# A change to a kernel

A Trainium2 kernel in raw Bass. Each change is traced through the code before it is run; then its result is given, and at the end why.

## The inputs

The reference program's inputs, by name, type and shape:

~~~text
x: float32 [4, 512, 512]
ctx_2048: float32 [4, 1601, 512]
g_xattn: float32 [1]
g_ffn: float32 [1]
L0_ffn_w_gate: float32 [512, 2048]
L0_ffn_w_up: float32 [512, 2048]
L0_ffn_w_down: float32 [2048, 512]
~~~

## The kernel

This version passes the check below. Parts that the changes do not touch are left out, as marked.

~~~python
from contextlib import ExitStack
import concourse.bass as bass
from concourse import mybir
F32 = mybir.dt.float32
F32R = mybir.dt.float32r
BF16 = mybir.dt.bfloat16
F16 = mybir.dt.float16
U32 = mybir.dt.uint32
ALU = mybir.AluOpType
ACT = mybir.ActivationFunctionType
AX = mybir.AxisListType
P = 128
HEADS = 16
HD = 32
EPS = 1e-5
MASKED = -1e30
S_BANKS = 2
M_BANKS = 3
P_RING = 8
def gated_cross_attention_ffn(nc, x, ctx_kv, g_xattn, g_ffn, w_gate, w_up, w_down, out):
    B, SQ, D = x.shape
    SK = ctx_kv.shape[1]
    INNER = w_gate.shape[1]
    QT = SQ // P
    HG = P // HD
    G = D // P
    UNITS = B * G
    KT = -(-SK // P)
    KLAST = SK - (KT - 1) * P
    SHIFT = SK - SQ
    SKP = SK + SK % 2
    SCALE = float(HD) ** -0.5
    VW = HD + 1
    def q_start(kt):
        return max(0, (P * kt - SHIFT) // 2 * 2)
    def key_rows(kt):
        return KLAST if kt == KT - 1 else P
    MASKW = P + 2
    def diagonal(kt):
        c0 = P * kt - SHIFT
        if c0 + P <= 0:
            return None
        if c0 < 0:
            return 1 - c0, MASKW - (1 - c0)
        return 0, min(MASKW, SQ - q_start(kt))
    def max_chunks(t):
        end = SHIFT + P * t + P + 1
        end += end % 2
        cuts = list(range(0, end, 512)) + [end]
        if cuts[-2] > end - P:
            cuts[-2] = end - P
        return [(a, b - a) for a, b in zip(cuts, cuts[1:])]
    CHUNKS = [(t, a, w) for t in range(QT) for a, w in max_chunks(t)]
    NCH = len(CHUNKS)
    PER_T = [len(max_chunks(t)) for t in range(QT)]
    EXPS = 2 * KT
    GROUPS = -(-KT // 4)
    TG = GROUPS + 1
    STACK_DMAS = 2 * 3 * 2
    SCAN = G * INNER // 8
# ... lines 61 to 63 left out
    with ExitStack() as outer:
        def sem(name):
            return outer.enter_context(nc.semaphore(name))
        def keep(name, shape, dt=F32):
            return outer.enter_context(nc.sbuf_tensor(name, shape, dt))
        x_sb = keep("x_sb", [P, UNITS, QT, P])
        ident = keep("ident", [P, P])
        gates = keep("gates", [P, 2])
        tanhs = keep("tanhs", [P, 2])
        stats = keep("stats", [P, QT, 6])
        mv = keep("mv", [P, QT, 2])
        var = keep("var", [P, QT])
        root = keep("root", [P, QT])
        tmp_s = keep("tmp_s", [P, QT])
        mean = keep("mean", [P, B, QT])
        rstd = keep("rstd", [P, B, QT])
        w_raw = keep("w_raw", [P, 3, SCAN])
        inv_scale = keep("inv_scale", [P, 3])
        w_scale = keep("w_scale", [P, 3])
        w_loaded = [sem(f"w_loaded{i}") for i in range(3)]
        ln_chain = sem("ln_chain")
        rstd_ready = sem("rstd_ready")
        gates_loaded = sem("gates_loaded")
        tanh_ready = sem("tanh_ready")
        x_loaded = [sem("x_loaded_first"), sem("x_loaded_rest")]
        sp_passed = sem("sp_passed")
        pool_passed = sem("pool_passed")
        dve_passed = sem("dve_passed")
        NORM_LINKS = 14
        def norm_stats(dve, turn, b):
            done = [NORM_LINKS * turn]
            v, y, t = (w[:, :] for w in (var, root, tmp_s))
            def link(ins):
                ins.then_inc(ln_chain, 1)
                done[0] += 1
                dve.wait_ge(ln_chain, done[0])
            for n in range(QT):
                xs = x_sb[:, :, n, :].rearrange("p (b g) d -> p b g d", b=B)[:, b]
                last = dve.bn_stats(stats[:, n, :], xs)
            link(last)
            dve.sem_inc(dve_passed, 1)
            for n in range(QT):
                last = dve.bn_aggr(mv[:, n, :], stats[:, n, :])
            link(last)
            dve.tensor_copy(mean[:, b, :], mv[:, :, 0])
            link(dve.tensor_scalar(v, mv[:, :, 1], EPS, None, ALU.add))
            link(dve.reciprocal(t, v))
            link(dve.tensor_scalar(t.bitcast(U32), t.bitcast(U32), 1, None, ALU.logical_shift_right))
            link(dve.tensor_scalar(y, t, 0.97 * 2.0 ** 63.5, None, ALU.mult))
            for step in range(3):
                link(dve.tensor_tensor(t, y, y, ALU.mult))
                link(dve.scalar_tensor_tensor(t, t, -0.5, v, ALU.mult, ALU.mult))
                if step < 2:
                    link(dve.scalar_tensor_tensor(y, t, 1.5, y, ALU.add, ALU.mult))
            dve.scalar_tensor_tensor(rstd[:, b, :], t, 1.5, y, ALU.add, ALU.mult).then_inc(rstd_ready, 1)
        JB = INNER // SQ
        M = 4
        PIECES = 6 * JB
        ORDER = [(0, 0), (0, 1), *((j - k // 2, k) for j in range(1, JB) for k in range(3)), (JB - 1, 2)]
        w_rest = sem("w_rest")
        def load_piece(sp, q):
            j, kind, half = *ORDER[q // 2], q % 2
            if q >= 3:
                sp.wait_ge(w_rest, q - 2)
            dst = w_raw[:, q % 3, :].rearrange("p (a n) -> p a n", a=2)
            if kind < 2:
                w = (w_gate, w_up)[kind].rearrange("(c p) n -> p c n", p=P)
                src = w[:, 2 * half:2 * half + 2, SQ * j:SQ * j + SQ]
            else:
                src = w_down[SQ * j:SQ * j + SQ, :].rearrange("(p m) d -> p m d", m=M)[:, 2 * half:2 * half + 2, :]
            sp.dma_start(dst, src).then_inc(w_loaded[q % 3], 16)
        with ExitStack() as ctx:
            def sb(name, shape, dt=F32):
                return ctx.enter_context(nc.sbuf_tensor(name, shape, dt))
            def pb(name, shape, dt=F32):
                return ctx.enter_context(nc.psum_tensor(name, shape, dt))
# ... lines 140 to 144 left out
            qT_lo = sb("qT_lo", [P, SQ], F32R)
            k_stack = sb("k_stack", [3 * HD + 1, 4 * 2, SKP], F32R)
            q_stack = sb("q_stack", [3 * HD + 1, 4 * 2, SQ], F32R)
            xq = sb("xq", [P, 2, QT, P])
            probs = sb("probs", [P, P_RING, SQ])
# ... lines 150 to 170 left out
            ones_row = sem("ones_row")
# ... lines 172 to 180 left out
            scan_read = sem("scan_read")
# ... lines 182 to 195 left out
            x_added = sem("x_added")
            block = ctx.enter_context(nc.Block())
            LOOPS = UNITS // 2 - 1
            def all_periods(eng, period):
                period(0, 0, True, 2)
                with eng.Fori(0, LOOPS) as it:
                    for c in range(1, 4):
                        period(it, c, True, 2)
                    period(it + 1, 0, True, 2)
                for c in range(1, 4):
                    period(LOOPS, c, False, 3 - c)
            CUTS = [0, 2, 4, 5, 8, 11, 14, 17, 19, 21, 23, 24, 25, 26]
            def chunks_at(p, c, kt, left):
                if isinstance(p, int) and p == 0:
                    return [(1 + i // (2 * NCH), 1 + i // (2 * NCH), i % (2 * NCH)) for i in range(4 * kt, 4 * kt + 4)]
                return [(p + 2, (c + 2) % 4, i) for i in range(CUTS[kt], CUTS[kt + 1])] if left == 2 else []
            def score_bank(kt, hh, left):
                return ps_s[hh] if left == 2 or (kt + left) % 2 == 1 else ps_max[hh]
            START_BANKS = [ps_t, ps_m, ps_s[0], ps_s[1], ps_t]
            START_CHUNKS = {14: 0, 17: 1, 20: 2, 22: 3, 24: 4}
            def turn_bank(v, i):
                return START_BANKS[i] if isinstance(v, int) and v < 2 else ps_t
            def max_reads_before(p, i):
                n = 2 * NCH
                last = i - M_BANKS if i >= M_BANKS else (n - 1 - (n - 1 - i) % M_BANKS) - n
                return n * p + last + 1 + M_BANKS
            TURN_STEPS = {0: {8: 0, 10: 1, 12: 2}, 1: {1: 3, 3: 4}}
            def join_step(p):
                return 7 if isinstance(p, int) and p == 0 else 0
            def row_steps(p):
                return (9, 10) if isinstance(p, int) and p == 0 else (4, 5)
            @block.sync
            def _(sp):
                for i, g in enumerate((g_xattn, g_ffn)):
                    sp.dma_start(gates[:, i:i + 1], g.rearrange("(a n) -> a n", a=1).partition_broadcast(P)
                                 ).then_inc(gates_loaded, 16)
                def load_kv(b, g, par):
                    src = ctx_v[b, g]
                    sp.dma_start(kv_sb[:, par, 0:KT - 1, :],
                                 src[0:(KT - 1) * P, :].rearrange("(t p) d -> p t d", p=P)
                                 ).then_inc(kv_loaded[par], 16)
                    sp.dma_start(kv_sb[0:KLAST, par, KT - 1, :], src[(KT - 1) * P:SK, :]
                                 ).then_inc(kv_loaded[par], 16)
                def load_x(b):
                    for g in range(G):
                        sp.dma_start(x_sb[:, b * G + g, :, :], x_v[:, b, g]).then_inc(x_loaded[min(b, 1)], 16)
                def scan_weights(n):
                    if not (isinstance(n, int) and n == 0):
                        sp.wait_ge(scan_read, 3 * n)
                        sp.sem_inc(sp_passed, 1)
                    for i, w in enumerate((w_gate, w_up, w_down)):
                        src = w.rearrange("a n -> (a n)").rearrange("(p n k) -> n p k", p=P, k=SCAN)
                        sp.dma_start(w_raw[:, i, :], src[n]).then_inc(scan_loaded, 16)
                def fill_stacks(v, par, r):
                    if not (isinstance(v, int) and v < 2):
                        sp.wait_ge(s_ready, EXPS * (2 * (v - 2) + r + 1))
                    for done, stack, parts in ((TG - 1, k_stack, (kT_hi, kT_hi, kT_lo)),
                                               (TG, q_stack, (qT_hi, qT_lo, qT_hi))):
                        sp.wait_ge(lo_ready, TG * v + done)
                        for j in (2 * r, 2 * r + 1):
                            for n, part in enumerate(parts):
                                sp.dma_start(stack[HD * n:HD * n + HD, 4 * par + j, :].bitcast(F32),
                                             part[HD * j:HD * j + HD, :].bitcast(F32)
                                             ).then_inc(stack_loaded[2 * par + r], 16)
                def free_kv(v):
                    sp.wait_ge(t_ready, TG * v + GROUPS)
                    sp.sem_inc(sp_passed, 1)
                    sp.wait_ge(v_ready, 2 * (v + 1))
                    sp.sem_inc(sp_passed, 1)
                load_kv(0, 0, 0)
                load_x(0)
# ... lines 267 to 273 left out
                fill_stacks(1, 1, 0)
                def period(it, c, more, left):
                    par, r = c // 2, c % 2
                    u = 2 * it + par
                    if r == 0 and (more or c == 0):
                        fill_stacks(u + 1, 1 - par, 1)
                    if c == 1:
                        scan_weights(it)
                    if r == 1 and more:
                        free_kv(u + 1)
                        if c == 1:
                            load_kv((it + 1) // 2, 2 * ((it + 1) % 2) + 1, 1)
                        else:
                            load_kv(((it + 2) // 2) % B, 2 * ((it + 2) % 2), 0)
                        fill_stacks(u + 2, par, 0)
                all_periods(sp, period)
                sp.wait_ge(scan_read, 24)
                for q in range(3):
                    load_piece(sp, q)
                sp.wait_ge(kv_loaded[0], 32 * (UNITS // 2 + 1))
            @block.gpsimd
            def _(pool):
                pool.memset(ident[:, :], 0.0)
                pool.memset(ident_b[:, :], 0.0)
                pool.memset(kT_hi[:, SK:SKP].bitcast(F32), 0.0)
                pool.memset(kT_lo[:, SK:SKP].bitcast(F32), 0.0)
                pool.memset(mask_k[:, :], 0.0)
                pool.memset(mask_q[:, :], 0.0).then_inc(consts_zero, 1)
                pool.wait_ge(consts_zero, 1)
                for m in (ident, ident_b):
                    pool.affine_select(out=m[:, :], in_=m[:, :], compare_op=ALU.not_equal, fill=1.0,
                                       base=0, pattern=[[-1, P]], channel_multiplier=1)
                pool.affine_select(out=mask_k[:, :], in_=mask_k[:, :], compare_op=ALU.is_gt, fill=MASKED,
                                   base=0, pattern=[[1, MASKW]], channel_multiplier=-1)
                pool.affine_select(out=mask_q[:, :], in_=mask_q[:, :], compare_op=ALU.is_gt, fill=MASKED,
                                   base=0, pattern=[[-1, P]], channel_multiplier=1).then_inc(consts_ready, 1)
                pool.memset(v_ones[:, :, :, :, :], 1.0)
                pool.memset(oT[:, :, :], 0.0).then_inc(consts_zero, 1)
                def copy_v(v, loads, par):
                    pool.wait_ge(kv_loaded[par], 32 * loads)
                    if not (isinstance(v, int) and v < 2):
                        pool.wait_ge(pv_done, 2 * EXPS * (v - 1) + P_RING)
                    pool.sem_inc(pool_passed, 1)
                    pool.tensor_copy(v_ones[:, par, 0:KT - 1, :, 0:HD],
                                     kv_sb[:, par, 0:KT - 1, :].rearrange("p t (h d) -> p t h d", h=HG)
                                     ).then_inc(v_ready, 1)
                    pool.tensor_copy(v_ones[0:KLAST, par, KT - 1, :, 0:HD],
                                     kv_sb[0:KLAST, par, KT - 1, :].rearrange("p (h d) -> p h d", h=HG)
                                     ).then_inc(v_ready, 1)
                pool.wait_ge(consts_zero, 2)
                copy_v(0, 1, 0)
                def period(it, c, more, left):
                    par = c // 2
                    if c == 0 or (c == 2 and more):
                        copy_v(2 * it + par + 1, it + 1 + par, 1 - par)
                all_periods(pool, period)
                pool.wait_ge(amax_ready, 1)
                pool.partition_all_reduce(amax_all[:, :], amax[:, :], P, bass.bass_isa.ReduceOp.max
                                          ).then_inc(amax_shared, 1)
            @block.scalar
            def _(act):
                act.sem_inc(exp_done, S_BANKS)
                act.sem_inc(o_copied, 1)
                act.wait_ge(gates_loaded, 32)
                act.activation(tanhs[:, :], gates[:, :], ACT.Tanh).then_inc(tanh_ready, 1)
                def round_hi(v, i):
                    act.wait_ge(t_ready, TG * v + i + 1)
                    if i < GROUPS:
                        w = min(512, SK - 512 * i)
                        act.activation(kT_hi[:, 512 * i:512 * i + w], turn_bank(v, i)[:, 0:w], ACT.Copy).then_inc(hi_ready, 1)
                    else:
                        act.activation(qT_hi[:, :], turn_bank(v, i)[:, :], ACT.Copy).then_inc(hi_ready, 1)
                def copy_row(p, c, hh):
                    act.wait_ge(row_ready, 2 * p + hh + 1)
                    act.activation(q_stack[3 * HD:3 * HD + 1, 2 * c + hh, :], ps_m[3 * HD:3 * HD + 1, :],
                                   ACT.Copy).then_inc(row_copied, 1)
                def copy_o(p, c):
                    act.wait_ge(pv_done, EXPS * (p + 1) + P_RING)
                    act.wait_ge(ot_ready, p + 1)
                    act.activation(oT[:, c % 2, :], ps_o[0:64 + VW, :], ACT.Copy).then_inc(o_copied, 1)
                for i in range(TG):
                    round_hi(0, i)
                for i in (0, 1):
                    act.wait_ge(stack_loaded[i], 16 * STACK_DMAS)
                for i in range(TG):
                    round_hi(1, i)
                for hh in range(2):
                    copy_row(0, 0, hh)
                def period(it, c, more, left):
                    p = 4 * it + c
                    u = 2 * it + c // 2
                    for kt in range(KT):
                        K, w = key_rows(kt), SQ - q_start(kt)
                        for hh in range(2):
                            e = 2 * kt + hh
                            act.wait_ge(s_ready, EXPS * p + e + 1)
                            act.wait_ge(pv_done, EXPS * p + e + 1)
                            act.activation(probs[0:K, (EXPS * c + e) % P_RING, 0:w], score_bank(kt, hh, left)[0:K, 0:w],
                                           ACT.Exp, scale=SCALE).then_inc(exp_done, 1)
                        if kt == 0:
                            if not (isinstance(p, int) and p == 0):
                                copy_o(p - 1, (c + 3) % 4)
                        if more and kt in TURN_STEPS[c % 2]:
                            if TURN_STEPS[c % 2][kt] == 0:
                                for r in range(2):
                                    act.wait_ge(stack_loaded[2 * (1 - c // 2) + r],
                                                16 * STACK_DMAS * (it + 1 + c // 2))
                            round_hi(u + 2, TURN_STEPS[c % 2][kt])
                        if left and kt in row_steps(p):
                            copy_row(p + 1, (c + 1) % 4, row_steps(p).index(kt))
                all_periods(act, period)
                copy_o(4 * LOOPS + 3, 3)
            @block.vector
            def _(dve):
                dve.sem_inc(max_read, M_BANKS)
                dve.memset(ps_o[:, :], 0.0)
                dve.memset(k_stack[3 * HD:3 * HD + 1, :, :].bitcast(F32), 1.0).then_inc(ones_row, 1)
                def unit_norms(turn, b):
                    dve.wait_ge(rstd_ready, turn + 1)
                    for dst, src in ((mean_u, mean), (rstd_u, rstd)):
                        dve.tensor_copy(
                            dst[:, :, :].rearrange("p (b g) t -> p b g t", b=B)[:, b],
                            src[:, b, :].unsqueeze(1).to_broadcast([P, G, QT])
                            ).then_inc(unit_stats, 1)
                def norm_q(v, par, tiles):
                    for t in tiles:
                        last = dve.tensor_scalar(xq[:, par, t, :], x_sb[:, v, t, :], mean_u[:, v, t:t + 1],
                                                 rstd_u[:, v, t:t + 1], ALU.subtract, ALU.mult)
                    if QT - 1 in tiles:
                        last.then_inc(xq_ready, 1)
                def rest_lo(v, i):
                    dve.wait_ge(hi_ready, TG * v + i + 1)
                    if i < GROUPS:
                        s = slice(512 * i, min(SK, 512 * i + 512))
                        dve.tensor_tensor(kT_lo[:, s], turn_bank(v, i)[:, 0:s.stop - s.start], kT_hi[:, s].bitcast(F32),
                                          ALU.subtract).then_inc(lo_ready, 1)
                    else:
                        dve.tensor_tensor(qT_lo[:, :], turn_bank(v, i)[:, :], qT_hi[:, :].bitcast(F32),
                                          ALU.subtract).then_inc(lo_ready, 1)
                def read_max(p, c, i):
                    hh, n = i // NCH, i % NCH
                    dve.wait_ge(max_scored, 2 * NCH * p + i + 1)
                    dve.tensor_reduce(max_part[:, c % 2, hh, n:n + 1], ps_max[i % M_BANKS][:, 0:CHUNKS[n][2]],
                                      AX.X, ALU.max).then_inc(max_read, 1)
                def join_max(p, c):
                    dve.wait_ge(max_read, 2 * NCH * (p + 1) + M_BANKS)
                    n, t = PER_T[0], PER_T.index(PER_T[-1])
                    dve.tensor_reduce(neg_max[:, c % 2, :, 0:t],
                                      max_part[:, c % 2, :, 0:n * t].rearrange("p h (t n) -> p h t n", n=n),
                                      AX.X, ALU.max, negate=True).then_inc(neg_ready, 1)
                    dve.tensor_reduce(neg_max[:, c % 2, :, t:QT],
                                      max_part[:, c % 2, :, n * t:NCH].rearrange("p h (t n) -> p h t n", t=QT - t),
                                      AX.X, ALU.max, negate=True).then_inc(neg_ready, 1)
                def add_attention(p, c, u):
                    o = ps_m[:, :].rearrange("p (t w) -> p t w", t=QT)
                    dve.wait_ge(ot_ready, p + 3)
                    dve.reciprocal(den_inv[:, :, :], o[:, :, HD:HD + 65:64]).then_inc(tail_chain, 1)
                    dve.wait_ge(tail_chain, 2 * p + 1)
                    for hh in range(2):
                        last = dve.scalar_tensor_tensor(
                            att[:, :, hh, :], o[:, :, 64 * hh:64 * hh + HD], tanhs[:, 0:1],
                            den_inv[:, :, hh:hh + 1].to_broadcast([P, QT, HD]), ALU.mult, ALU.mult)
                    last.then_inc(tail_chain, 1)
                    dve.wait_ge(tail_chain, 2 * p + 2)
                    xs = x_sb[:, u, :, 64 * (c % 2):64 * (c % 2) + 64]
                    dve.tensor_tensor(xs, xs, att[:, :, :, :].rearrange("p t h d -> p t (h d)"),
                                      ALU.add).then_inc(x_added, 1)
                for i in range(GROUPS):
                    rest_lo(0, i)
                dve.wait_ge(x_loaded[0], 16 * G)
                norm_stats(dve, 0, 0)
                unit_norms(0, 0)
                dve.wait_ge(unit_stats, 2)
                norm_q(0, 0, range(QT))
                rest_lo(0, GROUPS)
                for i in range(2 * NCH):
                    read_max(0, 0, i)
                    if i < QT:
                        norm_q(1, 1, (i,))
                    if i in START_CHUNKS:
                        rest_lo(1, START_CHUNKS[i])
                join_max(0, 0)
                dve.wait_ge(tanh_ready, 1)
                NORM_STEPS = [4, 6, 7, 9]
                def read_scan(n, i):
                    dve.wait_ge(scan_loaded, 48 * (n + 1))
                    dve.tensor_reduce(amax_part[:, i, n, :], w_raw[:, i, :], AX.X, ALU.max,
                                      apply_absolute_value=True).then_inc(scan_read, 1)
                def join_scans():
                    dve.wait_ge(scan_read, 24)
                    dve.tensor_reduce(amax[:, :], amax_part[:, :, :, 0], AX.X, ALU.max).then_inc(amax_ready, 1)
                def weight_scales():
                    dve.wait_ge(amax_shared, 1)
                    dve.tensor_scalar(amax[:, :], amax_all[:, :], 1e-30, None, ALU.max).then_inc(scale_chain, 1)
                    dve.wait_ge(scale_chain, 1)
                    dve.tensor_scalar(pow2[:, :].bitcast(U32), amax[:, :].bitcast(U32), 0x7F800000, None,
                                      ALU.bitwise_and).then_inc(scale_chain, 1)
                    dve.wait_ge(scale_chain, 2)
                    dve.tensor_scalar(inv_scale[:, :], pow2[:, :], 2.0 ** -14, None, ALU.mult
                                      ).then_inc(scale_chain, 1)
                    dve.wait_ge(scale_chain, 3)
                    dve.reciprocal(w_scale[:, :], inv_scale[:, :]).then_inc(scale_chain, 1)
                def period(it, c, more, left):
                    p = 4 * it + c
                    u = 2 * it + c // 2
                    if c == 2 and not more:
                        join_scans()
                    if c == 3 and not more:
                        weight_scales()
                        norm_stats(dve, LOOPS + 1, B - 2)
                    for kt in range(KT):
                        if left and kt == join_step(p):
                            join_max(p + 1, (c + 1) % 4)
                        for chunk in chunks_at(p, c, kt, left):
                            read_max(*chunk)
                        if kt == 2:
                            prev = 2 * it - 1 if c == 0 else 2 * it + (c - 1) // 2
                            if not (isinstance(p, int) and p == 0):
                                add_attention(p - 1, (c + 3) % 4, prev)
                        if more and kt in TURN_STEPS[c % 2]:
                            rest_lo(u + 2, TURN_STEPS[c % 2][kt])
                        if c % 2 == 0 and more and kt in NORM_STEPS:
                            if kt == NORM_STEPS[0]:
                                dve.wait_ge(unit_stats, 2 * ((it + 1) // 2 + 1) if not isinstance(it, int) else 2)
                            norm_q((u + 2) % UNITS, c // 2, (NORM_STEPS.index(kt),))
                        if c == 1 and kt in (6, 8, 10):
                            read_scan(it, (6, 8, 10).index(kt))
                        if c == 3 and more and kt == 8:
                            dve.wait_ge(x_loaded[1], 16 * G * (B - 1))
                            norm_stats(dve, it + 1, (it + 1) % B)
                            unit_norms(it + 1, (it + 1) % B)
                all_periods(dve, period)
                add_attention(4 * LOOPS + 3, 3, 2 * LOOPS + 1)
            @block.tensor
            def _(pe):
                pe.sem_inc(pv_done, P_RING)
                pe.sem_inc(ot_ready, 2)
                pe.wait_ge(consts_ready, 1)
                pe.wait_ge(ones_row, 1)
                def turn(v, loads, par, i):
                    bank = turn_bank(v, i)
                    if not (isinstance(v, int) and v < 2):
                        pe.wait_ge(lo_ready, TG * v + i)
                    elif i == TG - 1 or v == 1:
                        pe.wait_ge(lo_ready, TG * v + 1 if i == TG - 1 else TG)
                    if i < GROUPS:
                        pe.wait_ge(kv_loaded[par], 32 * loads)
                        for t in range(4 * i, min(KT, 4 * i + 4)):
                            K = key_rows(t)
                            last = pe.transpose(bank[:, P * (t % 4):P * (t % 4) + K], kv_sb[0:K, par, t, :],
                                                ident[0:K, 0:K])
                    else:
                        pe.wait_ge(xq_ready, v + 1)
                        for t in range(QT):
                            last = pe.transpose(bank[:, P * t:P * t + P], xq[:, par, t, :], ident[:, :])
                    last.then_inc(t_ready, 1)
                def score_max(p, c, i):
                    hh, n = i // NCH, i % NCH
                    t, a, w = CHUNKS[n]
                    bank = ps_max[i % M_BANKS]
                    pe.wait_ge(max_read, max_reads_before(p, i))
                    masked = n + 1 == NCH or CHUNKS[n + 1][0] != t
                    last = pe.matmul(bank[:, 0:w], q_stack[0:3 * HD, 2 * c + hh, P * t:P * t + P],
                                     k_stack[0:3 * HD, 2 * c + hh, a:a + w], start=True, stop=True)
                    if masked:
                        last = pe.matmul(bank[:, w - P:w], ident_b[:, :], mask_q[:, :], start=False, stop=True,
                                         skip_group_check=True)
                    last.then_inc(max_scored, 1)
                def max_row(p, c, hh):
                    pe.wait_ge(neg_ready, 2 * (p + 1))
                    for t in range(QT):
                        last = pe.matmul(ps_m[3 * HD:3 * HD + 1, P * t:P * t + P], neg_max[:, c % 2, hh, t:t + 1],
                                         ident_b[:, :], start=True, stop=True)
                    last.then_inc(row_ready, 1)
                def score(p, c, kt, hh, left):
# ... lines 549 to 551 left out
                    if left == 2 or (left == 1 and e < 4):
                        pe.wait_ge(exp_done, EXPS * p + e + 1)
                        if left == 1 and e == 2:
                            pe.wait_ge(max_read, 8 * NCH * (LOOPS + 1) + M_BANKS)
                    else:
                        pe.wait_ge(exp_done, EXPS * p + e - 1)
                    d = diagonal(kt)
                    last = pe.matmul(bank[0:K, 0:SQ - q0], k_stack[:, slot, P * kt:P * kt + K],
                                     q_stack[:, slot, q0:SQ], start=True, stop=True)
                    if d:
# ... lines 562 to 564 left out
                    last.then_inc(s_ready, 1)
                def values(p, c, kt, hh, unit=None):
                    K, q0, e = key_rows(kt), q_start(kt), 2 * kt + hh
                    pe.wait_ge(exp_done, EXPS * p + e + 1 + S_BANKS)
                    if kt == 0 and hh == 0:
                        pe.wait_ge(o_copied, p + 1)
                        pe.wait_ge(v_ready, 2 * unit + 2)
                    pe.matmul(ps_o[64 * hh:64 * hh + VW, q0:SQ],
                              v_ones[0:K, c // 2, kt, 2 * (c % 2) + hh, 0:VW],
                              probs[0:K, (EXPS * c + e) % P_RING, 0:SQ - q0],
                              start=kt == 0, stop=kt == KT - 1, skip_group_check=True).then_inc(pv_done, 1)
                def turn_o(p, c):
                    pe.wait_ge(o_copied, p + 2)
                    for t in range(QT):
                        last = pe.transpose(ps_m[:, P * t:P * t + 64 + VW], oT[:, c % 2, P * t:P * t + P],
                                            ident[0:64 + VW, 0:64 + VW])
                    last.then_inc(ot_ready, 1)
                for i in range(TG):
                    turn(0, 1, 0, i)
                pe.wait_ge(stack_loaded[0], 16 * STACK_DMAS)
                for i in range(2 * NCH):
                    score_max(0, 0, i)
                    if i in START_CHUNKS:
                        turn(1, 1, 1, START_CHUNKS[i])
                pe.wait_ge(lo_ready, 2 * TG)
                max_row(0, 0, 0)
                pe.wait_ge(row_copied, 1)
                max_row(0, 0, 1)
                def period(it, c, more, left):
                    p = 4 * it + c
                    u = 2 * it + c // 2
                    first = isinstance(p, int) and p == 0
                    if left == 2:
                        if first:
                            pe.wait_ge(stack_loaded[1], 16 * STACK_DMAS)
                        else:
                            pe.wait_ge(stack_loaded[(c + 2) % 4], 16 * STACK_DMAS * (it + 1 + c // 2))
                    for kt in range(KT):
                        chunks = chunks_at(p, c, kt, left)
                        half = len(chunks) // 2
                        if kt == 0:
                            pe.wait_ge(row_copied, 2 * (p + 1))
                        score(p, c, kt, 0, left)
                        for chunk in chunks[:half]:
                            if first and chunk[0] == 2 and chunk[2] == 0:
                                pe.wait_ge(stack_loaded[2], 16 * STACK_DMAS)
                            score_max(*chunk)
                        score(p, c, kt, 1, left)
                        if more and kt in TURN_STEPS[c % 2]:
                            turn(u + 2, it + 2, c // 2, TURN_STEPS[c % 2][kt])
                        if kt == 2 and not first:
                            turn_o(p - 1, (c + 3) % 4)
                        if left and kt == row_steps(p)[0]:
                            if not first:
                                pe.wait_ge(x_added, p)
                            max_row(p + 1, (c + 1) % 4, 0)
                        if left and kt == row_steps(p)[1]:
                            pe.wait_ge(row_copied, 2 * (p + 1) + 1)
                            max_row(p + 1, (c + 1) % 4, 1)
                        for hh in range(2):
                            if kt > 0:
                                values(p, c, kt - 1, hh, u)
                            elif not first:
                                values(p - 1, (c + 3) % 4, KT - 1, hh)
                        for chunk in chunks[half:]:
                            if first and chunk[0] == 2 and chunk[2] == 0:
                                pe.wait_ge(stack_loaded[2], 16 * STACK_DMAS)
                            score_max(*chunk)
                all_periods(pe, period)
                p = 4 * LOOPS + 3
                for hh in range(2):
                    values(p, 3, KT - 1, hh)
                pe.wait_ge(x_added, p)
                turn_o(p, 3)
        with ExitStack() as ctx:
            def sb(name, shape, dt=F32):
                return ctx.enter_context(nc.sbuf_tensor(name, shape, dt))
            def pb(name, shape, dt=F32):
                return ctx.enter_context(nc.psum_tensor(name, shape, dt))
            IT = JB * M
            X_SCALE = 256.0
            HID_SCALE = 2.0 ** -50
# ... lines 647 to 687 left out
            def weights_of(q):
                j, kind, half = *ORDER[q // 2], q % 2
                if kind < 2:
                    hi, lo = ((wg_hi, wg_lo), (wu_hi, wu_lo))[kind]
                    return kind, *(w[:, 2 * half:2 * half + 2, SQ * j:SQ * j + SQ] for w in (hi, lo))
                return kind, *(w[:, j, 2 * half:2 * half + 2, :] for w in (wd_hi, wd_lo))
            def raw(q):
                return w_raw[:, q % 3, :].rearrange("p (a n) -> p a n", a=2)
            def pieces_after(i):
                j, m = i // M, i % M
                q = 4 + 6 * j + 2 * (m - 1)
                return range(q, q + 2) if m < 3 and 4 <= q < PIECES else ()
            def all_batches(eng, batch):
                batch(0)
                with eng.Fori(1, B - 1) as b:
                    batch(b)
                batch(B - 1)
            def is_batch(b, n):
                return isinstance(b, int) and b == n
            XT_BANKS = [ps_g[0], ps_u[0], ps_g[1], ps_u[1]]
            @block.sync
            def _(sp):
                for q in range(3, PIECES):
                    load_piece(sp, q)
                def store(b):
                    for t in range(QT):
                        sp.wait_ge(y_ready, QT * b + t + 1)
                        sp.sem_inc(sp_passed, 1)
                        xv = x_sb[:, :, t, :].rearrange("p (b g) d -> p b g d", b=B)
                        sp.dma_start(out_v[b, t].rearrange("p (g d) -> p g d", g=G), xv[:, b]).then_inc(y_stored, 16)
                with sp.Fori(0, B) as b:
                    store(b)
                sp.wait_ge(y_stored, 16 * B * QT)
            @block.scalar
            def _(act):
                def split(q):
                    kind, hi, _lo = weights_of(q)
                    act.wait_ge(w_loaded[q % 3], 16 * (q // 3 + 1))
                    act.activation(hi, raw(q), ACT.Copy, scale=w_scale[:, kind:kind + 1]).then_inc(w_round, 1)
                def turned_hi(b):
                    for c in range(G):
                        act.wait_ge(xt_turned, G * b + c + 1)
                        if c == 0 and not is_batch(b, 0):
                            act.wait_ge(up_ready, IT * b)
                        act.activation(xT_hi[:, c, :], XT_BANKS[c][:, :], ACT.Copy, scale=X_SCALE
                                       ).then_inc(xt_hi_ready, 1)
                def batch(b):
                    first = is_batch(b, 0)
                    if first:
                        for q in (0, 1):
                            split(q)
                        turned_hi(0)
                        for q in (2, 3):
                            split(q)
                        act.wait_ge(factors, 2)
                    for i in range(IT):
                        n = IT * b + i
                        s = i % 2
                        act.wait_ge(gate_ready, n + 1)
                        if not (first and i < 2):
                            act.wait_ge(hid_ready, n - 1)
                        act.activation(silu[:, s, :], ps_g[s][:, :], ACT.Tanh, scale=tanh_scale[:, 0:1]
                                       ).then_inc(tanh_done, 1)
                        act.wait_ge(hid_ready, n + 1)
                        if i % M == 0 and not (first and i == 0):
                            act.wait_ge(kept_ready, JB * b + i // M)
                        act.activation(mag[:, i % M, :], hid[:, s, :], ACT.Abs).then_inc(mag_ready, 1)
                        act.activation(hid_hi[:, i % M, :], hid[:, s, :], ACT.Copy).then_inc(hid_hi_ready, 1)
                        if first:
                            for q in pieces_after(i):
                                split(q)
                    if not is_batch(b, B - 1):
                        turned_hi(b + 1)
                all_batches(act, batch)
            @block.vector
            def _(dve):
                def norm_tokens(b, tiles):
                    if 0 in tiles and not is_batch(b, 0):
                        dve.wait_ge(xt_turned, G * b)
                    for t in tiles:
                        dve.tensor_scalar(xn[:, t, :, :],
                                          x_sb[:, :, t, :].rearrange("p (b g) d -> p b g d", b=B)[:, b],
                                          mean[:, b, t:t + 1], rstd[:, b, t:t + 1], ALU.subtract, ALU.mult).then_inc(xn_ready, 1)
                def turned_lo(b):
                    for c in range(G):
                        dve.wait_ge(xt_hi_ready, G * b + c + 1)
                        dve.scalar_tensor_tensor(xT_lo[:, c, :], XT_BANKS[c][:, :], X_SCALE, xT_hi[:, c, :],
                                                 ALU.mult, ALU.subtract).then_inc(xt_lo_ready, 1)
                def split(q):
                    kind, hi, lo = weights_of(q)
                    dve.wait_ge(w_round, q + 1)
                    dve.scalar_tensor_tensor(lo, raw(q), w_scale[:, kind:kind + 1], hi, ALU.mult, ALU.subtract
                                             ).then_inc(w_rest, 1)
# ... lines 781 to 808 left out
                def add_down(b, tiles):
                    for t in tiles:
                        dve.wait_ge(down_ready, QT * b + t + 1)
                        xv = x_sb[:, :, t, :].rearrange("p (b g) d -> p b g d", b=B)[:, b]
                        dve.scalar_tensor_tensor(xv, ps_d[t][:, :].rearrange("p (g d) -> p g d", g=G),
                                                 out_scale[:, 0:1], xv, ALU.mult, ALU.add).then_inc(y_ready, 1)
                def batch(b):
                    first = is_batch(b, 0)
# ... lines 817 to 823 left out
                    for i in range(IT):
# ... lines 825 to 827 left out
                        dve.scalar_tensor_tensor(silu[:, s, :], silu[:, s, :], 1.0, ps_g[s][:, :],
                                                 ALU.add, ALU.mult).then_inc(silu_ready, 1)
                        dve.wait_ge(silu_ready, n + 1)
                        dve.wait_ge(up_ready, n + 1)
                        if not (first and i < 2):
                            dve.wait_ge(hid_lo_ready, n - 1)
                        dve.scalar_tensor_tensor(hid[:, s, :], silu[:, s, :], HID_SCALE, ps_u[s][:, :],
                                                 ALU.mult, ALU.mult).then_inc(hid_ready, 1)
                        dve.wait_ge(hid_hi_ready, n + 1)
                        dve.tensor_tensor(hid_lo[:, i % M, :], hid[:, s, :], hid_hi[:, i % M, :],
                                          ALU.subtract).then_inc(hid_lo_ready, 1)
                        if first:
                            for q in pieces_after(i):
                                split(q)
                        if first and i == STATS_TILE:
                            norm_stats(dve, LOOPS + 2, B - 1)
                        if not first and i in ADD_TILES:
                            add_down(b - 1, ADD_TILES[i])
                        if not is_batch(b, B - 1) and i in NORM_TILES:
                            norm_tokens(b + 1, NORM_TILES[i])
                        if i == IT - 1 and not is_batch(b, B - 1):
                            turned_lo(b + 1)
                        if i % M == M - 1:
                            select(JB * b + i // M)
                STATS_TILE = 10
                ADD_TILES = {2: (0, 1), 4: (2,), 5: (3,)}
                NORM_TILES = {12: (0, 1), 13: (2, 3)}
                dve.tensor_scalar(tanh_scale[:, :], inv_scale[:, 0:1], 0.5 / X_SCALE, None, ALU.mult
                                  ).then_inc(factors, 1)
                dve.tensor_scalar(out_scale[:, :], inv_scale[:, 0:1], inv_scale[:, 1:2],
                                  0.5 / (X_SCALE * X_SCALE * HID_SCALE), ALU.mult, ALU.mult).then_inc(factors, 1)
                dve.wait_ge(factors, 2)
                dve.tensor_scalar(out_scale[:, :], out_scale[:, :], inv_scale[:, 2:3], tanhs[:, 1:2],
                                  ALU.mult, ALU.mult).then_inc(factors, 1)
                dve.wait_ge(factors, 3)
                all_batches(dve, batch)
                add_down(B - 1, range(QT))
            @block.tensor
            def _(pe):
                def down(b, j, behind=None):
                    k = JB * b + j
                    pe.wait_ge(kept_ready, k + 1)
                    if j == 0 and not is_batch(b, 0):
                        pe.wait_ge(y_ready, QT * b)
                    for t in range(QT):
# ... lines 873 to 886 left out
                def turn_x(b):
                    pe.wait_ge(xn_ready, QT * (b + 1))
                    for c in range(G):
                        if not is_batch(b, 0):
                            pe.wait_ge(hid_ready if c % 2 else silu_ready, IT * b - 1 + c // 2)
                        for t in range(QT):
                            last = pe.transpose(XT_BANKS[c][:, P * t:P * t + P], xn[:, t, c, :], ident[:, :])
                        last.then_inc(xt_turned, 1)
                def batch(b):
# ... lines 896 to 899 left out
                    for i in range(IT):
# ... lines 901 to 903 left out
                        if first and m == 0:
                            pe.wait_ge(w_rest, 6 * j + 2 - (2 if j else 0))
                        for w_hi, w_lo, bank, read, ready in ((wg_hi, wg_lo, ps_g[s], silu_ready, gate_ready),
                                                              (wu_hi, wu_lo, ps_u[s], hid_ready, up_ready)):
                            if not (first and i < 2):
                                pe.wait_ge(read, n - 1)
                            if first and m == 0 and bank is ps_u[0]:
                                pe.wait_ge(w_rest, 6 * j + 4 - (2 if j else 0))
                            cols = slice(SQ * j + m, SQ * j + SQ, M)
                            for c in range(G):
# ... lines 914 to 927 left out
_INS = ["x", "ctx_2048", "g_xattn", "g_ffn", "L0_ffn_w_gate", "L0_ffn_w_up", "L0_ffn_w_down"]
def kernel(**inputs):
# ... lines 930 to 935 left out
    for name in _INS:
        a = _np.ascontiguousarray(inputs[name])
        arrays[f"in_{name}_dram"] = a
        args.append(nc.dram_tensor(f"in_{name}_dram", a.shape, _mybir.dt.from_np(a.dtype), kind="ExternalInput").ap())
    shape = _np.asarray(inputs["x"]).shape
    y = nc.dram_tensor("out_0_dram", shape, _mybir.dt.float32, kind="ExternalOutput").ap()
# ... lines 942 to 945 left out
~~~

## The check

Each version is built for the chip and then run in the instruction-level simulator with its race detector on. The run must end, and the outputs must be finite and agree with the reference within bounds. A version can fail by a data race, a semaphore race, a deadlock, NaN or inf, wrong values, a read of memory that it has not written, or a refusal by the build. The simulator fills memory that was never written with NaN and refuses most reads of bytes that still belong to an earlier tile.

## Change 1, to the kernel above

~~~diff
--- before.py
+++ after.py
@@ -89,33 +89,37 @@
         sp_passed = sem("sp_passed")
         pool_passed = sem("pool_passed")
         dve_passed = sem("dve_passed")
-        NORM_LINKS = 14
-        def norm_stats(dve, turn, b):
-            done = [NORM_LINKS * turn]
+        NORM_PARTS = QT + 4
+        NORM_LINKS = [0] * QT + [1, 6, 9, 12, 14]
+        def norm_part(dve, turn, b, i):
+            done = [NORM_LINKS[-1] * turn + NORM_LINKS[i]]
             v, y, t = (w[:, :] for w in (var, root, tmp_s))
             def link(ins):
                 ins.then_inc(ln_chain, 1)
                 done[0] += 1
                 dve.wait_ge(ln_chain, done[0])
-            for n in range(QT):
-                xs = x_sb[:, :, n, :].rearrange("p (b g) d -> p b g d", b=B)[:, b]
-                last = dve.bn_stats(stats[:, n, :], xs)
-            link(last)
-            dve.sem_inc(dve_passed, 1)
-            for n in range(QT):
-                last = dve.bn_aggr(mv[:, n, :], stats[:, n, :])
-            link(last)
-            dve.tensor_copy(mean[:, b, :], mv[:, :, 0])
-            link(dve.tensor_scalar(v, mv[:, :, 1], EPS, None, ALU.add))
-            link(dve.reciprocal(t, v))
-            link(dve.tensor_scalar(t.bitcast(U32), t.bitcast(U32), 1, None, ALU.logical_shift_right))
-            link(dve.tensor_scalar(y, t, 0.97 * 2.0 ** 63.5, None, ALU.mult))
-            for step in range(3):
+            if i < QT:
+                xs = x_sb[:, :, i, :].rearrange("p (b g) d -> p b g d", b=B)[:, b]
+                last = dve.bn_stats(stats[:, i, :], xs)
+                if i == QT - 1:
+                    link(last)
+                    dve.sem_inc(dve_passed, 1)
+            elif i == QT:
+                for n in range(QT):
+                    last = dve.bn_aggr(mv[:, n, :], stats[:, n, :])
+                link(last)
+                dve.tensor_copy(mean[:, b, :], mv[:, :, 0])
+                link(dve.tensor_scalar(v, mv[:, :, 1], EPS, None, ALU.add))
+                link(dve.reciprocal(t, v))
+                link(dve.tensor_scalar(t.bitcast(U32), t.bitcast(U32), 1, None, ALU.logical_shift_right))
+                link(dve.tensor_scalar(y, t, 0.97 * 2.0 ** 63.5, None, ALU.mult))
+            else:
                 link(dve.tensor_tensor(t, y, y, ALU.mult))
                 link(dve.scalar_tensor_tensor(t, t, -0.5, v, ALU.mult, ALU.mult))
-                if step < 2:
+                if i < NORM_PARTS - 1:
                     link(dve.scalar_tensor_tensor(y, t, 1.5, y, ALU.add, ALU.mult))
-            dve.scalar_tensor_tensor(rstd[:, b, :], t, 1.5, y, ALU.add, ALU.mult).then_inc(rstd_ready, 1)
+                else:
+                    dve.scalar_tensor_tensor(rstd[:, b, :], t, 1.5, y, ALU.add, ALU.mult).then_inc(rstd_ready, 1)
         JB = INNER // SQ
         M = 4
         PIECES = 6 * JB
@@ -240,9 +244,8 @@
                     for g in range(G):
                         sp.dma_start(x_sb[:, b * G + g, :, :], x_v[:, b, g]).then_inc(x_loaded[min(b, 1)], 16)
                 def scan_weights(n):
-                    if not (isinstance(n, int) and n == 0):
-                        sp.wait_ge(scan_read, 3 * n)
-                        sp.sem_inc(sp_passed, 1)
+                    sp.wait_ge(scan_read, 3 * n + 3)
+                    sp.sem_inc(sp_passed, 1)
                     for i, w in enumerate((w_gate, w_up, w_down)):
                         src = w.rearrange("a n -> (a n)").rearrange("(p n k) -> n p k", p=P, k=SCAN)
                         sp.dma_start(w_raw[:, i, :], src[n]).then_inc(scan_loaded, 16)
@@ -287,7 +290,7 @@
                             load_kv(((it + 2) // 2) % B, 2 * ((it + 2) % 2), 0)
                         fill_stacks(u + 2, par, 0)
                 all_periods(sp, period)
-                sp.wait_ge(scan_read, 24)
+                sp.wait_ge(scan_read, 24 + 3)
                 for q in range(3):
                     load_piece(sp, q)
                 sp.wait_ge(kv_loaded[0], 32 * (UNITS // 2 + 1))
@@ -321,6 +324,8 @@
                                      kv_sb[0:KLAST, par, KT - 1, :].rearrange("p (h d) -> p h d", h=HG)
                                      ).then_inc(v_ready, 1)
                 pool.wait_ge(consts_zero, 2)
+                pool.memset(k_stack[3 * HD:3 * HD + 1, :, :].bitcast(F32), 1.0).then_inc(ones_row, 1)
+                pool.wait_ge(ones_row, 1)
                 copy_v(0, 1, 0)
                 def period(it, c, more, left):
                     par = c // 2
@@ -387,7 +392,7 @@
             def _(dve):
                 dve.sem_inc(max_read, M_BANKS)
                 dve.memset(ps_o[:, :], 0.0)
-                dve.memset(k_stack[3 * HD:3 * HD + 1, :, :].bitcast(F32), 1.0).then_inc(ones_row, 1)
+                dve.sem_inc(scan_read, 3)
                 def unit_norms(turn, b):
                     dve.wait_ge(rstd_ready, turn + 1)
                     for dst, src in ((mean_u, mean), (rstd_u, rstd)):
@@ -441,7 +446,8 @@
                 for i in range(GROUPS):
                     rest_lo(0, i)
                 dve.wait_ge(x_loaded[0], 16 * G)
-                norm_stats(dve, 0, 0)
+                for i in range(NORM_PARTS):
+                    norm_part(dve, 0, 0, i)
                 unit_norms(0, 0)
                 dve.wait_ge(unit_stats, 2)
                 norm_q(0, 0, range(QT))
@@ -460,7 +466,7 @@
                     dve.tensor_reduce(amax_part[:, i, n, :], w_raw[:, i, :], AX.X, ALU.max,
                                       apply_absolute_value=True).then_inc(scan_read, 1)
                 def join_scans():
-                    dve.wait_ge(scan_read, 24)
+                    dve.wait_ge(scan_read, 24 + 3)
                     dve.tensor_reduce(amax[:, :], amax_part[:, :, :, 0], AX.X, ALU.max).then_inc(amax_ready, 1)
                 def weight_scales():
                     dve.wait_ge(amax_shared, 1)
@@ -480,7 +486,8 @@
                         join_scans()
                     if c == 3 and not more:
                         weight_scales()
-                        norm_stats(dve, LOOPS + 1, B - 2)
+                        for i in range(NORM_PARTS):
+                            norm_part(dve, LOOPS + 1, B - 2, i)
                     for kt in range(KT):
                         if left and kt == join_step(p):
                             join_max(p + 1, (c + 1) % 4)
@@ -498,9 +505,10 @@
                             norm_q((u + 2) % UNITS, c // 2, (NORM_STEPS.index(kt),))
                         if c == 1 and kt in (6, 8, 10):
                             read_scan(it, (6, 8, 10).index(kt))
-                        if c == 3 and more and kt == 8:
+                        if c == 3 and more and 0 <= kt - 3 < NORM_PARTS:
                             dve.wait_ge(x_loaded[1], 16 * G * (B - 1))
-                            norm_stats(dve, it + 1, (it + 1) % B)
+                            norm_part(dve, it + 1, (it + 1) % B, kt - 3)
+                        if c == 3 and more and kt == 3 + NORM_PARTS:
                             unit_norms(it + 1, (it + 1) % B)
                 all_periods(dve, period)
                 add_attention(4 * LOOPS + 3, 3, 2 * LOOPS + 1)
@@ -509,7 +517,6 @@
                 pe.sem_inc(pv_done, P_RING)
                 pe.sem_inc(ot_ready, 2)
                 pe.wait_ge(consts_ready, 1)
-                pe.wait_ge(ones_row, 1)
                 def turn(v, loads, par, i):
                     bank = turn_bank(v, i)
                     if not (isinstance(v, int) and v < 2):
@@ -586,6 +593,7 @@
                     score_max(0, 0, i)
                     if i in START_CHUNKS:
                         turn(1, 1, 1, START_CHUNKS[i])
+                pe.wait_ge(ones_row, 1)
                 pe.wait_ge(lo_ready, 2 * TG)
                 max_row(0, 0, 0)
                 pe.wait_ge(row_copied, 1)
@@ -840,7 +848,8 @@
                             for q in pieces_after(i):
                                 split(q)
                         if first and i == STATS_TILE:
-                            norm_stats(dve, LOOPS + 2, B - 1)
+                            for part in range(NORM_PARTS):
+                                norm_part(dve, LOOPS + 2, B - 1, part)
                         if not first and i in ADD_TILES:
                             add_down(b - 1, ADD_TILES[i])
                         if not is_batch(b, B - 1) and i in NORM_TILES:
~~~

### Trace

1. Hunks in order.
   - `norm_stats` becomes `norm_part(dve, turn, b, i)`. It touches `x_sb`, `stats`, `mv`, `var`, `root`, `tmp_s`, `mean`, `rstd`, `ln_chain`, `rstd_ready`, `dve_passed`.
   - `scan_weights` waits unconditionally for `3 * n + 3` on `scan_read`; `sp_passed` gets one more increment.
   - SP waits for `24 + 3` before `load_piece`.
   - Pool gains the `k_stack` ones-row memset, `ones_row` and a wait on it; DVE loses that memset and gains `dve.sem_inc(scan_read, 3)`.
   - The opening, the c == 3 tail and the FFN run all parts in a loop. `join_scans` waits for 27.
   - In the steady loop the parts are spread over kt = 3, 4, ..., with `unit_norms` at `kt == 3 + NORM_PARTS`.
   - PE's wait on `ones_row` moves from its start to just before `lo_ready, 2 * TG`.

2. Sizes. `START_BANKS` has five entries, so TG = 5 and GROUPS = 4. `NORM_STEPS` has four tiles, so QT = 4 and SQ = 512. `CUTS` has 14 entries, so KT = 13 and kt runs 0..12; its last value is 26 = 2·NCH. Eight scans (24 reads) run for it = 0..LOOPS, so LOOPS = 7, UNITS = 16. `4 * XT_BANKS` shows G = 4, so B = 4.

3. Do the `NORM_LINKS` offsets match the links made? NORM_PARTS = 8 and the list is 0,0,0,0,1,6,9,12,14. Part 3 links once, reaching 1. Part 4 links the aggregate, add, reciprocal, shift and multiply, reaching 6. Parts 5 and 6 link three each, reaching 9 and 12. Part 7 links two, reaching 14, then writes `rstd`. Turn 1 starts from 14. The `for step in range(3)` body maps to parts 5, 6, 7 with `i < NORM_PARTS - 1` standing for `step < 2`. The counts agree.

4. Does the last part fit within a period? kt - 3 is 0..7 for kt = 3..10, and `unit_norms` is at kt = 11, below 13. Its `rstd_ready` wait of turn + 1 follows part 7. The next `norm_q` is at c == 0, kt = 4, of the next trip, behind the `unit_stats` wait. `var`, `root` and `tmp_s` are used by nothing printed in between. This closes.

5. `scan_read`. DVE adds 3 at start. Scan 0 waits for 3, and its reads need `scan_loaded` 48, so no read can precede SP's wait. Scan n waits 3n + 3, which is 3 plus three reads from each of n scans; scan 7 waits 24. The end is 27 for both SP and `join_scans`. DVE never waits for SP before its `sem_inc`, so no cycle. Who waits on `sp_passed` is not printed; the printed code only increments it.

6. The ones row. Pool writes partition 96 of `k_stack`, SBUF, as a memset it may do, with a start on a quadrant. `fill_stacks` writes rows 0..95 only, and `score_max` reads `0:3 * HD`, so neither needs it. The first reader of row 96 is `score` (its lines are partly left out; the printed matmul reads `k_stack[:, slot, ...]`). It runs after PE's `pe.wait_ge(ones_row, 1)`. One increment serves both waits. Pool waits for nothing from PE before it.

7. The removed early wait also covered `dve.memset(ps_o[:, :], 0.0)`, which preceded the old incrementing memset on DVE. What orders it now before PE's first write of `ps_o` in `values`? PE waits `lo_ready, 2 * TG`, raised by DVE ops issued after that memset, and then `exp_done`. This orders it.

8. Spread parts against `x_sb`. In period c = 3, kt = 2, DVE runs `add_attention(p - 1, (c + 3) % 4, prev)`, with prev = 2·it + 1. Its last op writes `x_sb[:, prev, :, 0:64]` and only raises `x_added`; DVE does not wait on it. Part 0 reads tile n = 0 of batch (it + 1) % 4 at kt = 3, immediately after.
   - it = 0: prev 1 (batch 0), part reads batch 1. Disjoint.
   - it = 3: prev 7 (batch 1), reads batch 0. Disjoint.
   - it = 4: prev 9 (batch 2), reads batch 1. Disjoint.
   - it = 5: prev 11 (batch 2), reads batch 6 % 4 = 2, units 8..11. Unit 11 is shared.
   - it = 6: prev 13 (batch 3), reads batch 3. Shared again.

9. Is anything at kt = 3 ordering that read behind the write? Between them DVE waits on `max_scored` for chunks 5, 6, 7 (`CUTS[3]` = 5 to `CUTS[4]` = 8), on `hi_ready` for `rest_lo(u + 2, 4)`, and on `x_loaded[1]`.
   - Chunk 7's PE side waits for the read of chunk 4. That read is in DVE's kt = 2, and `read_max` comes before `add_attention` there, so it is older than the write.
   - `hi_ready` goes back through ACT to PE's turn 4, which waits for `lo_ready` of rest_lo 3, at kt = 1. Older too. `xq_ready` is from period c = 2.
   - `x_loaded[1]` is a load long past.
   - The only wait on `x_added` in the loop is PE's, at `kt == row_steps(p)[0]` = 4.
   So no chain leads from the kt = 2 write to the kt = 3 read.

10. How was it ordered before? At kt = 8 DVE had already met `max_scored` for chunks 9 and 10, which PE issues at kt = 4 after `pe.wait_ge(x_added, p)`. Here `chunks[half:]` of 8, 9, 10 are 9 and 10. That also covers part 1, at kt = 4, since DVE's `read_max` of chunk 10 comes first. Only part 0 is exposed.

11. Does being on one engine suffice? The Trainium skill's VectorE page says the DRAIN does not make a same-engine read-after-write safe without a semaphore. On the measured chip one intervening DVE op did remove the stale read, and here three `read_max` reductions and a `rest_lo` stand between. But that is an observed timing result, not a semaphore order, and this kernel guards its read-after-write links by waits (`tail_chain`, `ln_chain`, `unit_stats`). A race detector looking for a semaphore order finds none.

12. Would the values be affected? The turn at it = 5 for batch 2 and that at it = 6 for batch 3 are recomputed by turns LOOPS + 1 and LOOPS + 2, so even a stale read would not show in the output. The fault is one of ordering only.

13. The other spots: the c == 3 tail call `norm_part(dve, LOOPS + 1, B - 2, i)` runs after `weight_scales`, before kt = 0, and reads batch 2. Its last add is at it = 6, c = 0, long since ordered. The FFN call's order is unchanged.

14. Weighing. The semaphore counts, ones row and scan shift hold. The single fault is part 0 at kt = 3, for it = 5 and 6, reading `x_sb` units that DVE's unwaited add just wrote. It is present on every schedule, without a deadlock or wrong value ahead of it. The forecast is a data race, with the doubt being whether the detector accepts same-engine order.

Verdict before the run: it fails with a data race (chance of passing: 24 in 100).

### Result

The version failed with a data race.

~~~text
RaceCondition: Single-core race (core 0)
READ(x_sb) without proper synchronization with prior op WRITE(x_sb) which is DVE instruction #1085, but this READ is only synchronized with DVE instructions through #1084.
Prior Instruction I-2144 : DVE TensorTensor out=[dt.float32@x_sb_set:R[DVE_tmp_2151][[8192, 128], [128, 4], [1, 64]]] in=[dt.float32@x_sb_set:R[DVE_tmp_2151][[8192, 128], [128, 4], [1, 64]], dt.float32@att_set:[[256, 128], [1, 256]]] op=AluOpType.add  update:S[x_added]++1
Current Instruction I-2170 : DVE BNStats out=[dt.float32@stats_set:[[24, 128], [1, 6]]] in=[dt.float32@x_sb_set:R[DVE_tmp_2177][[8192, 128], [512, 4], [1, 128]]] 
~~~

## Trying a fix

Steps 8 and 9 found it: I-2144, DVE #1085, is the add that raises `x_added`; I-2170 is part 0's BNStats, ordered only through #1084. The repair needs a wait for that add before part 0, which keeps the parts at their steps.

~~~diff
--- before.py
+++ after.py
@@ -506,4 +506,6 @@
                         if c == 1 and kt in (6, 8, 10):
                             read_scan(it, (6, 8, 10).index(kt))
+                        if c == 3 and more and kt == 3:
+                            dve.wait_ge(x_added, p)
                         if c == 3 and more and 0 <= kt - 3 < NORM_PARTS:
                             dve.wait_ge(x_loaded[1], 16 * G * (B - 1))
~~~

After `add_attention(p - 1, ...)` the count of `x_added` is exactly p, and the next increment comes from DVE after this wait, so the wait can end and counts the right add. It depends only on an earlier DVE op, so no cycle arises. Part 0 and all later parts follow it. The remaining risk is a second fault in a left-out line or in the spread parts that the first message hid; the recounted links make that unlikely. Chance of passing: 90 in 100.

The patched version passed the check.

The run confirms that a wait on `x_added` closes the race; the patched version was not run on a chip. It cures the fault and keeps every part at its step. The wait runs on all seven trips of the loop, although only two of them overlap. The opening, tail and FFN calls need no such mending. The other hunks passed together with this one, and none was tested alone.

## Why change 1 failed

The rule is that issue order on DVE is not an order for a read after a write: the reader needs a semaphore wait that leads back to that write, or an explicit drain between the two. That issue order is not accepted comes from the checker's message. Before the change, the read at kt = 8 had it through `max_scored` for chunks 9 and 10, behind PE's `pe.wait_ge(x_added, p)`.

Only the checker objects: the later turns recompute both batches' statistics, and the Trainium skill's VectorE page found one intervening DVE op enough to end the stale reads it measured.

The trace in hindsight. The forecast was right, by the true cause. Steps 8 and 9 decided it, and they hold.

Step 2 is false in "`4 * XT_BANKS` shows G = 4": the code has no such expression; `XT_BANKS` lists four banks, indexed by c in `range(G)`, and G = 4 stands. Step 4 is false in "of the next trip": `period(it + 1, 0, True, 2)` closes the same Fori trip. Step 1 is false in "`sp_passed` gets one more increment": every printed call passes `scan_weights` the Fori index or `LOOPS`, not the int 0, so the old guard skipped none of these calls and their count of increments is unchanged.

The result settles step 14's doubt: same-engine order was not accepted. The patched version keeps the `scan_read` shift, the Pool ones row and the moved `ones_row` wait, so those closings hold in simulation. Step 6 leaned on partly unprinted `score`.

To carry over. When work is moved earlier on DVE in a loop, find the semaphore wait that ordered its reads behind that engine's own earlier writes at the old place, and check, for each trip where the buffers overlap, that the new place still lies behind such a wait.
